# A change to a kernel

A Trainium2 kernel in raw Bass. Each change is traced through the code before it is run; then its result is given, and at the end why.

## The inputs

From the reference program:

~~~python
kernel_name = 'mk_gnn_preln_d1_gnn_r8_3a1a56'
_drawn_inputs = setup_inputs
def setup_inputs(seed: int=0):
    np.random.seed(seed)
    _w = jnp.asarray
    def _rec_inputs():
        import jax
        import jax.numpy as jnp
        _gk = jax.random.key(seed)
        x = -0.0009044 + 1 * jax.random.normal(jax.random.fold_in(_gk, 1), (12500, 32), jnp.float32)
        src = jax.random.randint(jax.random.fold_in(_gk, 2), (400000,), 0, 12500, jnp.int32)
        dst = jax.random.randint(jax.random.fold_in(_gk, 3), (400000,), 0, 12500, jnp.int32)
        _o = jnp.argsort(dst, stable=True)
        src = src[_o]
        dst = dst[_o]
        edge_attr_32 = 0.000196303 + 1.00016 * jax.random.normal(jax.random.fold_in(_gk, 11), (400000, 32), jnp.float32)
        return (x, src, dst, edge_attr_32)
    x, src, dst, edge_attr_32 = _rec_inputs()
    def _L0_gnn_setup():
        import jax, jax.numpy as jnp
        import numpy as np
        N_NODES = 6250
        N_EDGES = 100000
        X_DIM = 32
        E_DIM = 32
        HID = 64
        OUT = 32
        key = jax.random.key(seed)
        ks = jax.random.split(key, 6)
        x = jax.random.normal(ks[0], (N_NODES, X_DIM), dtype=jnp.float32)
        edge_index = jax.random.randint(ks[1], (2, N_EDGES), 0, N_NODES, dtype=jnp.int64)
        edge_attr = jax.random.normal(ks[2], (N_EDGES, E_DIM), dtype=jnp.float32)
        in_dim = 2 * X_DIM + E_DIM
        W1 = jax.random.normal(ks[3], (in_dim, HID), dtype=jnp.float32) * (1.0 / np.sqrt(in_dim))
        b1 = jnp.zeros((HID,), dtype=jnp.float32)
        W2 = jax.random.normal(ks[4], (HID, OUT), dtype=jnp.float32) * (1.0 / np.sqrt(HID))
        b2 = jnp.zeros((OUT,), dtype=jnp.float32)
        return {'x': x, 'edge_index': edge_index, 'edge_attr': edge_attr, 'W1': W1, 'b1': b1, 'W2': W2, 'b2': b2}
    _L0_gnn_all = _L0_gnn_setup()
    _L0_gnn_in = {k: v for k, v in _L0_gnn_all.items() if k in ('W1', 'b1', 'W2', 'b2')}
    del _L0_gnn_all
    return {'x': x, 'src': src, 'dst': dst, 'edge_attr_32': edge_attr_32, 'L0_gnn_W1': _L0_gnn_in['W1'], 'L0_gnn_b1': _L0_gnn_in['b1'], 'L0_gnn_W2': _L0_gnn_in['W2'], 'L0_gnn_b2': _L0_gnn_in['b2']}
def setup_inputs(seed=0):
    import zlib
    import numpy as np
    out = dict(_drawn_inputs(seed))
    spreads = {'L0_gnn_b1': (0.0, 0.1), 'L0_gnn_b2': (0.0, 0.1)}
    factors = {}
    for name, (base, spread) in spreads.items():
        noise = np.random.default_rng([zlib.crc32(name.encode()), seed]).standard_normal(out[name].shape)
        drawn = base * np.exp(spread * noise) if base else spread * noise
        out[name] = jnp.asarray(drawn.astype(out[name].dtype))
    for name, factor in factors.items():
        out[name] = (out[name] * factor).astype(out[name].dtype)
    return out
~~~

## The kernel

This version passes the check below. Parts that the changes do not touch are left out, as marked.

~~~python
from contextlib import ExitStack
import concourse.bass as bass
from concourse import mybir
F32, BF16, I32, U32 = mybir.dt.float32, mybir.dt.bfloat16, mybir.dt.int32, mybir.dt.uint32
ALU = mybir.AluOpType
ACT = mybir.ActivationFunctionType
AX_X = mybir.AxisListType.X
N, E, F, HID = 12500, 400000, 32, 64
EPS = 1e-5
P = 128
A = 4
R = 4
BLK = P * R
G = -(-E // (A * BLK))
while (E - G * BLK) % (A - 1):
    G += 1
LEN = G * BLK
S = (E - LEN) // (A - 1)
assert 0 < S <= LEN and (A - 1) * S + LEN == E
PN, NJ = 125, 100
assert PN * NJ == N
EP = E // PN
SEARCH = 640
BLOCKS = E // SEARCH
assert BLOCKS * SEARCH == E
HB = 5
NHB = NJ // HB
SLOTS = 4
PEEL = SLOTS + 1
assert (G - PEEL) % SLOTS == 0
TG = 32
NT = -(-G // TG)
ZCOL = 2000
ZDMAS = E * F // (P * ZCOL)
assert ZDMAS * P * ZCOL == E * F
D = 16
def value_or_none(v):
    return None if isinstance(v, int) and v <= 0 else v
def wait(eng, sem, v):
    if value_or_none(v) is not None:
        eng.wait_ge(sem, v)
def over_groups(eng, step):
    for g in range(PEEL):
        step(g, g % SLOTS)
    with eng.Fori(0, (G - PEEL) // SLOTS) as i:
        for k in range(SLOTS):
            step(i * SLOTS + (PEEL + k), (PEEL + k) % SLOTS)
def build(nc, x, src, dst, edge_attr, W1, b1, W2, b2, out):
    ctx = ExitStack()
    with ctx:
        def sb(name, shape, dt=F32):
            return ctx.enter_context(nc.sbuf_tensor(name, shape, dt))
        def bank(name):
            return ctx.enter_context(nc.psum_tensor(name, [P, 512], F32))
        def sem(name):
            return ctx.enter_context(nc.semaphore(name))
        h_dram = nc.dram_tensor("h_dram", [N, F], F32, kind="Internal").ap()
        dst_dram = nc.dram_tensor("dst_dram", [BLOCKS, SEARCH], F32, kind="Internal").ap()
        same_dram = nc.dram_tensor("same_dram", [E], BF16, kind="Internal").ap()
        first_rows = nc.dram_tensor("first_rows", [E + N, F], F32, kind="Internal").ap()
        run_max = nc.dram_tensor("run_max", [A * LEN + 1, F], F32, kind="Internal").ap()
        x_sb = sb("x_sb", [PN, NJ, F])
        h_sb = sb("h_sb", [PN, NJ, F])
        work = sb("work", [PN, 2 * HB * SEARCH])
        centred = work[:, 0:NJ * F].rearrange("p (j f) -> p j f", f=F)
        squared = work[:, NJ * F:2 * NJ * F].rearrange("p (j f) -> p j f", f=F)
        block_rows = work[:, :].rearrange("p (s k e) -> p s k e", s=2, k=HB)
        out_sb = work[:, 0:NJ * F].rearrange("p (j f) -> p j f", f=F)
        mean = sb("mean", [PN, NJ])
        var = sb("var", [PN, NJ])
        std = sb("std", [PN, NJ])
        rstd = sb("rstd", [PN, NJ])
        node_i = sb("node_i", [PN, NJ], I32)
        node = sb("node", [PN, NJ])
        coarse = sb("coarse", [PN, NJ])
        fine = sb("fine", [PN, NJ])
        block = sb("block", [PN, NJ])
        first = sb("first", [PN, NJ])
        nxt = sb("nxt", [PN, NJ])
        empty = sb("empty", [PN, NJ])
        tmp = sb("tmp", [PN, NJ])
        scatter_at = sb("scatter_at", [PN, NJ])
        last = sb("last", [PN, NJ])
        gather_at = sb("gather_at", [PN, NJ])
        junk = sb("junk", [PN, 2, SEARCH])
        ends_i = sb("ends_i", [1, BLOCKS], I32)
        ends_f = sb("ends_f", [1, BLOCKS])
        ends = sb("ends", [PN, BLOCKS])
        search_ix = sb("search_ix", [PN, 2 * HB], U32)
# ... lines 90 to 98 left out
        at_start = sb("at_start", [PN, A - 1, NJ])
        carry = sb("carry", [PN, A - 1, F])
        dst_i = sb("dst_i", [PN, EP], I32)
        dst_f = dst_i[:, :].bitcast(F32)
        before = sb("before", [PN, 1])
        before_i = sb("before_i", [PN, 1], I32)
        same = sb("same", [PN, EP], BF16)
        src_i = sb("src_i", [P, NT, BLK], I32)
        src_f = src_i[:, :, :].bitcast(F32)
        src_ix = sb("src_ix", [P, NT * TG, A, R], U32)
        zeros = sb("zeros", [P, ZCOL])
        ident = sb("ident", [P, P])
        ones = sb("ones", [1, PN])
        spread = sb("spread", [A, A, F], BF16)
# ... lines 113 to 120 left out
        first_at_r = sb("first_at_r", [P, 2, R, A, F])
# ... lines 122 to 124 left out
        ea_t = sb("ea_t", [P, 2, BLK])
        src_t = sb("src_t", [P, 2, BLK])
        dst_t = sb("dst_t", [P, 2, BLK])
        hid = sb("hid", [P, 2, 2, BLK])
        v_t = sb("v_t", [P, 2, BLK])
        max_t = sb("max_t", [P, 2, BLK])
        max_out = sb("max_out", [P, 2, A, R, F])
        ps_same, ps_ea, ps_src, ps_first = bank("ps_same"), bank("ps_ea"), bank("ps_src"), bank("ps_first")
        ps_hid = [bank("ps_hid0"), bank("ps_hid1")]
        ps_v, ps_back = bank("ps_v"), bank("ps_back")
        x_loaded, dst_loaded, ends_loaded, src_loaded = sem("x_loaded"), sem("dst_loaded"), sem("ends_loaded"), sem("src_loaded")
        weights_loaded, starts_loaded = sem("weights_loaded"), sem("starts_loaded")
        h_written, dst_written, same_written, rows_cleared = sem("h_written"), sem("dst_written"), sem("same_written"), sem("rows_cleared")
        zero_row_written, start_rows_read, start_rows_written = sem("zero_row_written"), sem("start_rows_read"), sem("start_rows_written")
        next_shifted = sem("next_shifted")
        zeros_made, consts_made, idents_made, src_padded = sem("zeros_made"), sem("consts_made"), sem("idents_made"), sem("src_padded")
        ln_step, std_made, h_made = sem("ln_step"), sem("std_made"), sem("h_made")
        dst_ready, same_made, ends_ready, ends_bcast, ends_copied = sem("dst_ready"), sem("same_made"), sem("ends_ready"), sem("ends_bcast"), sem("ends_copied")
        src_ready, src_turned, src_placed = sem("src_ready"), sem("src_turned"), sem("src_placed")
        coarse_done, search_staged, fine_done = sem("coarse_done"), sem("search_staged"), sem("fine_done")
        blocks_read = [sem("blocks_read0"), sem("blocks_read1")]
        place_step, first_made = sem("place_step"), sem("first_made")
        scatter_staged = sem("scatter_staged")
# ... lines 148 to 153 left out
        first_ordered, ea_ordered = sem("first_ordered"), sem("ea_ordered")
        same_spread, first_turned, ea_turned, srcs_turned = sem("same_spread"), sem("first_turned"), sem("ea_turned"), sem("srcs_turned")
        same_copied, ea_copied, src_copied, first_placed, dst_filled = sem("same_copied"), sem("ea_copied"), sem("src_copied"), sem("first_placed"), sem("dst_filled")
        hid_summed = [sem("hid_summed0"), sem("hid_summed1")]
# ... lines 158 to 162 left out
        def by_group(t):
            return bass.AP(t.tensor, 0, [[R * F, P], [S * F, A], [BLK * F, G], [1, R * F]])
# ... lines 165 to 167 left out
        max_view = run_max[0:A * LEN, :].rearrange("(a g p r) f -> p a g (r f)", a=A, g=G, p=P)
        dst_flat = dst.rearrange("(p e) -> p e", p=PN)
        block_ = ctx.enter_context(nc.Block())
        @block_.sync
        def _(sp):
            sp.dma_start(x_sb[:, :, :], x.rearrange("(p j) f -> p j f", p=PN)).then_inc(x_loaded, D)
            sp.dma_start(dst_i[:, :], dst_flat).then_inc(dst_loaded, D)
            sp.dma_start(before_i[1:PN, :], dst_flat[0:PN - 1, EP - 1:EP],
                         allow_slow_non_contiguous=True).then_inc(dst_loaded, D)
            sp.dma_start(ends_i[:, :], dst.rearrange("(o b e) -> o b e", o=1, e=SEARCH)[:, :, SEARCH - 1],
                         allow_slow_non_contiguous=True).then_inc(ends_loaded, D)
            sp.wait_ge(src_padded, 1)
            full = G // TG
            for a in range(A):
                sp.dma_start(src_i[a * TG:(a + 1) * TG, 0:full, :],
                             src[a * S:a * S + full * TG * BLK].rearrange("(t g e) -> g t e", g=TG, e=BLK)).then_inc(src_loaded, D)
                sp.dma_start(src_i[a * TG:a * TG + G - full * TG, full, :],
                             src[a * S + full * TG * BLK:a * S + LEN].rearrange("(g e) -> g e", e=BLK)).then_inc(src_loaded, D)
            sp.dma_start(start_ix[:, :], bass.AP(dst.tensor, 0, [[S, A], [1, 1]]).bitcast(U32),
                         allow_slow_non_contiguous=True).then_inc(starts_loaded, D)
            sp.dma_start(start_i[:, :], bass.AP(dst.tensor, S, [[0, PN], [S, A - 1]]),
                         allow_slow_non_contiguous=True).then_inc(starts_loaded, D)
            sp.wait_ge(consts_made, 4)
            for a in range(A):
# ... lines 192 to 195 left out
                sp.dma_start(w2_blk[a * HID:(a + 1) * HID, a, :], W2).then_inc(weights_loaded, D)
                sp.dma_start(b1_col[a * HID:(a + 1) * HID, :], b1.rearrange("(f o) -> f o", o=1)).then_inc(weights_loaded, D)
            sp.wait_ge(h_made, 1)
            sp.dma_start(h_dram.rearrange("(p j) f -> p j f", p=PN), h_sb[:, :, :]).then_inc(h_written, D)
            sp.wait_ge(dst_ready, 2)
            sp.dma_start(dst_dram.rearrange("b e -> (b e)").rearrange("(p e) -> p e", p=PN), dst_f).then_inc(dst_written, D)
            sp.wait_ge(same_made, 3)
            sp.dma_start(same_dram.rearrange("(p e) -> p e", p=PN), same[:, :]).then_inc(same_written, D)
            sp.dma_start(run_max[A * LEN:A * LEN + 1, :], zeros[0:1, 0:F]).then_inc(zero_row_written, D)
            sp.wait_ge(rows_cleared, D * ZDMAS)
            sp.wait_ge(start_rows_read, D)
            sp.dma_start(bass.AP(first_rows.tensor, 0, [[S * F, A], [1, F]]), start_rows[:, :]).then_inc(start_rows_written, D)
            sp.wait_ge(first_made, 3)
            sp.dma_start(nxt[0:PN - 1, NJ - 1:NJ], first[1:PN, 0:1], allow_slow_non_contiguous=True).then_inc(next_shifted, D)
            sp.wait_ge(same_written, D)
            def store(g, par):
                sp.wait_ge(max_copied, g + 1)
                sp.dma_start(max_view[:, :, bass.ds(g, 1), :].rearrange("p a o e -> p (a o) e"),
                             max_out[:, par, :, :, :].rearrange("p a r f -> p a (r f)")).then_inc(max_stored[par], D)
            def step(g, slot):
                wait(sp, ea_ordered, g - SLOTS + 1)
                sp.dma_start(ea_in[:, slot, :, :], ea_view[:, :, bass.ds(g, 1), :].rearrange("p a o e -> p (a o) e")).then_inc(ea_loaded[slot], D)
                wait(sp, same_spread, g - SLOTS + 1)
                sp.dma_start(same_in[:, slot, :], same_view[:, bass.ds(g, 1), :].rearrange("a o e -> a (o e)")).then_inc(same_loaded[slot], D)
                if isinstance(g, int) and g == 0:
                    for s in scattered:
                        sp.wait_ge(s, D * HB * NHB // 2)
                wait(sp, first_ordered, g - SLOTS + 1)
                sp.dma_start(first_in[:, slot, :, :], first_view[:, :, bass.ds(g, 1), :].rearrange("p a o e -> p (a o) e")).then_inc(first_loaded[slot], D)
                if not isinstance(g, int) or g >= PEEL:
                    store(g - PEEL, (slot - PEEL) % 2)
# ... lines 227 to 232 left out
            with sp.Fori(0, NHB // 2) as i:
                sp.wait_ge(final_done, i * 2 + 2)
                cols = bass.ds(i * (2 * HB), 2 * HB)
                sp.dma_start(out.rearrange("(p j) f -> p j f", p=PN)[:, cols, :], out_sb[:, cols, :]).then_inc(out_written, D)
            sp.wait_ge(out_written, D * NHB // 2)
        @block_.gpsimd
        def _(pool):
            pool.memset(zeros[:, :], 0.0).then_inc(zeros_made, 1)
            pool.memset(src_i[:, NT - 1, :], 0).then_inc(src_padded, 1)
            pool.memset(ident[:, :], 0.0).then_inc(consts_made, 1)
            pool.memset(spread[:, :, :], 0.0).then_inc(consts_made, 1)
            pool.memset(w1_blk[:, :, :, :], 0.0).then_inc(consts_made, 1)
            pool.memset(w2_blk[:, :, :], 0.0).then_inc(consts_made, 1)
            pool.memset(ones[:, :], 1.0).then_inc(idents_made, 1)
            pool.memset(before[:, :], -1.0).then_inc(idents_made, 1)
            pool.iota(node_i[:, :], pattern=[[1, NJ]], base=0, channel_multiplier=NJ).then_inc(idents_made, 1)
            pool.wait_ge(consts_made, 4)
            pool.affine_select(out=ident[:, :], in_=ident[:, :], compare_op=ALU.not_equal, fill=1.0,
                               base=0, pattern=[[-1, P]], channel_multiplier=1).then_inc(idents_made, 1)
            pool.affine_select(out=spread[:, :, :], in_=spread[:, :, :], compare_op=ALU.not_equal, fill=1.0,
                               base=0, pattern=[[-1, A], [0, F]], channel_multiplier=1).then_inc(idents_made, 1)
# ... lines 254 to 261 left out
                            in_offset=bass.IndirectOffsetOnAxis(ap=ix_ring[:, slot, a * R + r:a * R + r + 1], axis=0),
                        ).then_inc(src_gathered[slot], D)
            pool.wait_ge(starts_loaded, 2 * D)
            pool.wait_ge(h_written, D)
            pool.indirect_dma_start(out=start_rows[:, :], out_offset=None, in_=h_dram[:, :],
                                    in_offset=bass.IndirectOffsetOnAxis(ap=start_ix[:, 0:1], axis=0)).then_inc(start_rows_read, D)
            for g in range(SLOTS - 1):
                gather_group(g, g)
            def read_blocks(hb, half):
                pool.wait_ge(search_staged, hb + 1)
                pool.sem_inc(gathers_begun, 1)
                for k in range(HB):
                    pool.indirect_dma_start(
                        out=block_rows[:, half, k, :], out_offset=None, in_=dst_dram[:, :],
                        in_offset=bass.IndirectOffsetOnAxis(ap=search_ix[:, half * HB + k:half * HB + k + 1], axis=0),
                    ).then_inc(blocks_read[half], D)
            pool.wait_ge(dst_written, D)
            for half in range(2):
                read_blocks(half, half)
            with pool.Fori(1, NHB // 2) as i:
# ... lines 282 to 311 left out
                        ).then_inc(max_gathered[half], D)
        @block_.scalar
        def _(act):
            act.wait_ge(zeros_made, 1)
            cleared = first_rows[0:E, :].rearrange("n f -> (n f)").rearrange("(z p c) -> z p c", p=P, c=ZCOL)
            for z in range(ZDMAS):
                act.dma_start(cleared[z], zeros[:, :]).then_inc(rows_cleared, D)
            act.wait_ge(src_loaded, 2 * A * D)
            for t in range(NT):
                nc.scalar.copy(src_f[:, t, :], src_i[:, t, :]).then_inc(src_ready, 1)
            def place_src(t):
                act.wait_ge(src_turned, t + 1)
                bk = (ps_same, ps_ea)[t % 2]
                nc.scalar.copy(src_ix[:, t * TG:(t + 1) * TG, :, :],
                               bk[:, :].rearrange("p (r a g) -> p g a r", r=R, a=A)).then_inc(src_placed, 1)
            def stage_ix(g, slot, gathered):
                if gathered is not None:
                    act.wait_ge(src_gathered[slot], gathered)
                nc.scalar.copy(ix_ring[:, slot, :],
                               src_ix[:, bass.ds(g, 1), :, :].rearrange("p o a r -> p (o a r)")).then_inc(ix_staged, 1)
            place_src(0)
            act.wait_ge(src_placed, 1)
            for g in range(SLOTS):
                stage_ix(g, g, None)
            act.wait_ge(ln_step, 7)
            nc.scalar.activation(std[:, :], var[:, :], ACT.Sqrt).then_inc(std_made, 1)
            for t in range(1, NT):
                place_src(t)
            act.wait_ge(ends_bcast, 1)
            nc.scalar.copy(ends[:, 0:500], ps_src[0:PN, 0:500]).then_inc(ends_copied, 1)
            nc.scalar.copy(ends[:, 500:BLOCKS], ps_first[0:PN, 0:BLOCKS - 500]).then_inc(ends_copied, 1)
            act.wait_ge(src_placed, NT)
            act.wait_ge(weights_loaded, D * (4 * A + 4))
            def finish(g, par):
                act.wait_ge(v_summed, g + 1)
                wait(act, max_scanned, g - 1)
                nc.scalar.activation(v_t[:, par, :], ps_v[:, :], ACT.Identity, bias=b2_col[:, 0:1]).then_inc(v_copied, 1)
# ... lines 349 to 355 left out
            def step(g, slot, stored, landed):
                par = slot % 2
                order_rows(g, slot, landed)
                act.wait_ge(same_spread, g + 1)
                wait(act, max_scanned, g - 1)
                nc.scalar.copy(same_t[:, par, :], ps_same[:, :]).then_inc(same_copied, 1)
                act.wait_ge(ea_turned, g + 1)
                wait(act, hid_summed[1], g - 1)
                nc.scalar.copy(ea_t[:, par, :].rearrange("p (q r) -> p q r", r=R),
                               ps_ea[:, :].rearrange("p (r q) -> p q r", r=R)).then_inc(ea_copied, 1)
                if not isinstance(g, int) or g >= 1:
                    finish(g - 1, 1 - par)
                act.wait_ge(hid_summed[0], g + 1)
                wait(act, v_summed, g - 1)
                nc.scalar.activation(hid[:, par, 0, :], ps_hid[0][:, :], ACT.Relu, bias=b1_col[:, 0:1]).then_inc(hid_made[0], 1)
                if not isinstance(g, int) or g >= 1:
                    hand_out(g - 1, 1 - par, stored)
            def hand_out(g, par, stored):
                act.wait_ge(max_turned, g + 1)
                wait(act, max_stored[par], stored)
                nc.scalar.copy(max_out[:, par, :, :, :],
                               ps_back[:, :].rearrange("p (r a f) -> p a r f", r=R, a=A)).then_inc(max_copied, 1)
# ... lines 378 to 388 left out
            hand_out(G - 1, (G - 1) % 2, D * ((G - 1) // 2))
        @block_.tensor
        def _(pe):
            pe.wait_ge(idents_made, 5)
            for t in range(NT):
                pe.wait_ge(src_ready, t + 1)
                wait(pe, src_placed, t - 1)
                bk = (ps_same, ps_ea)[t % 2]
                for r in range(R):
                    mm = nc.tensor.transpose(bk[:, r * P:(r + 1) * P], src_f[:, t, r:BLK:R], ident[:, :])
                mm.then_inc(src_turned, 1)
            pe.wait_ge(ends_ready, 1)
            nc.tensor.matmul(ps_src[0:PN, 0:500], ones[0:1, :], ends_f[0:1, 0:500], start=True, stop=True)
            nc.tensor.matmul(ps_first[0:PN, 0:BLOCKS - 500], ones[0:1, :], ends_f[0:1, 500:BLOCKS],
                             start=True, stop=True).then_inc(ends_bcast, 1)
            pe.wait_ge(ends_copied, 2)
            pe.wait_ge(src_placed, NT)
            pe.wait_ge(weights_loaded, D * (4 * A + 4))
            def turn(bk, tile, buf):
                for r in range(R):
                    mm = nc.tensor.transpose(bk[:, r * P:(r + 1) * P],
                                             tile[:, buf, r, :, :].rearrange("p a f -> p (a f)"), ident[:, :])
                return mm
            def inputs(g, slot, landed):
                pe.wait_ge(same_loaded[slot], landed(D))
                wait(pe, same_copied, g)
                nc.tensor.matmul(ps_same[:, :], spread[:, :, :].rearrange("k a f -> k (a f)"), same_in[:, slot, :],
                                 start=True, stop=True).then_inc(same_spread, 1)
                pe.wait_ge(first_ordered, g + 1)
                wait(pe, dst_filled, g)
                turn(ps_first, first_at_r, slot % 2).then_inc(first_turned, 1)
                pe.wait_ge(ea_ordered, g + 1)
                wait(pe, ea_copied, g)
                turn(ps_ea, ea_at_r, slot % 2).then_inc(ea_turned, 1)
                pe.wait_ge(src_gathered[slot], landed(D * A * R))
                wait(pe, src_copied, g)
                turn(ps_src, src_in, slot).then_inc(srcs_turned, 1)
            def layer_one(g, par):
                pe.wait_ge(dst_filled, g + 1)
                pe.wait_ge(ea_copied, g + 1)
                pe.wait_ge(src_copied, g + 1)
                for q in range(2):
                    wait(pe, hid_made[q], g)
                    rows = slice(q * 2 * F, (q + 1) * 2 * F)
                    for n, (part, t) in enumerate(((1, dst_t), (2, ea_t), (0, src_t))):
                        mm = nc.tensor.matmul(ps_hid[q][:, :], w1_blk[rows, part, :, :].rearrange("k a h -> k (a h)"),
                                              t[rows, par, :], start=(n == 0), stop=(n == 2))
                    mm.then_inc(hid_summed[q], 1)
            def layer_two(g, par):
                wait(pe, v_copied, g)
# ... lines 439 to 449 left out
            def step(g, slot, landed):
                par = slot % 2
                inputs(g, slot, landed)
                if not isinstance(g, int) or g >= 1:
                    layer_two(g - 1, 1 - par)
                layer_one(g, par)
                if not isinstance(g, int) or g >= 1:
                    turn_back(g - 1, 1 - par)
# ... lines 458 to 465 left out
        @block_.vector
        def _(dve):
            V = nc.vector
            dve.wait_ge(x_loaded, D)
            V.tensor_reduce(mean[:, :], x_sb[:, :, :], AX_X, ALU.add).then_inc(ln_step, 1)
            dve.wait_ge(ln_step, 1)
            V.tensor_scalar(mean[:, :], mean[:, :], 1.0 / F, None, ALU.mult).then_inc(ln_step, 1)
            dve.wait_ge(ln_step, 2)
            V.tensor_tensor(centred, x_sb[:, :, :], mean[:, :].unsqueeze(2).broadcast_to([PN, NJ, F]), ALU.subtract).then_inc(ln_step, 1)
# ... lines 475 to 483 left out
            V.scalar_tensor_tensor(out=h_sb[:, :, :], in0=centred, scalar=0.0,
                                   in1=rstd[:, :].unsqueeze(2).broadcast_to([PN, NJ, F]),
                                   op0=ALU.max, op1=ALU.mult).then_inc(h_made, 1)
            dve.wait_ge(ends_loaded, D)
            V.tensor_copy(ends_f[:, :], ends_i[:, :]).then_inc(ends_ready, 1)
            dve.wait_ge(idents_made, 5)
            dve.wait_ge(dst_loaded, 2 * D)
            V.tensor_copy(dst_f, dst_i[:, :]).then_inc(dst_ready, 1)
            V.tensor_copy(node[:, :], node_i[:, :]).then_inc(dst_ready, 1)
            V.memset(before_i[0:1, :], -1).then_inc(same_made, 1)
            dve.wait_ge(same_made, 1)
            V.tensor_copy(before[:, :], before_i[:, :]).then_inc(same_made, 1)
            dve.wait_ge(dst_ready, 2)
            V.tensor_tensor(same[:, 1:EP], dst_f[:, 1:EP], dst_f[:, 0:EP - 1], ALU.is_equal)
            dve.wait_ge(same_made, 2)
            V.tensor_tensor(same[:, 0:1], dst_f[:, 0:1], before[:, :], ALU.is_equal).then_inc(same_made, 1)
            dve.wait_ge(ends_copied, 2)
            def count_blocks(j, buf):
                wait(dve, coarse_done, j - 1)
                V.tensor_scalar(junk[:, buf, 0:BLOCKS], ends[:, :], node[:, bass.ds(j, 1)], None, ALU.is_lt, ALU.add,
                                accum_out=coarse[:, bass.ds(j, 1)]).then_inc(coarse_done, 1)
            count_blocks(0, 0)
            count_blocks(1, 1)
            with dve.Fori(1, NJ // 2) as i:
                for buf in range(2):
                    count_blocks(i * 2 + buf, buf)
            dve.wait_ge(coarse_done, NJ)
            V.tensor_scalar(block[:, :], coarse[:, :], float(BLOCKS - 1), None, ALU.min).then_inc(coarse_done, 1)
            dve.wait_ge(coarse_done, NJ + 1)
            def stage_search(hb, half):
                V.tensor_copy(search_ix[:, half * HB:(half + 1) * HB],
                              block[:, bass.ds(hb * HB, HB)]).then_inc(search_staged, 1)
            def count_below(hb, half, landed):
                dve.wait_ge(blocks_read[half], landed)
                for k in range(HB):
                    col = bass.ds(hb * HB + k, 1)
                    if k >= 2:
                        dve.wait_ge(fine_done, hb * HB + (k - 1))
                    V.tensor_scalar(junk[:, k % 2, :], block_rows[:, half, k, :], node[:, col], None, ALU.is_lt, ALU.add,
                                    accum_out=fine[:, col]).then_inc(fine_done, 1)
                dve.wait_ge(fine_done, hb * HB + HB)
# ... lines 525 to 529 left out
                    stage_search(i * 2 + (half + 2), half)
            for half in range(2):
                count_below(NHB - 2 + half, half, D * HB * NHB // 2)
            V.scalar_tensor_tensor(out=first[:, :], in0=block[:, :], scalar=float(SEARCH), in1=fine[:, :],
                                   op0=ALU.mult, op1=ALU.add).then_inc(first_made, 1)
            V.memset(nxt[:, NJ - 1:NJ], float(E)).then_inc(first_made, 1)
            dve.wait_ge(first_made, 2)
            V.tensor_copy(nxt[:, 0:NJ - 1], first[:, 1:NJ]).then_inc(first_made, 1)
# ... lines 538 to 547 left out
            def stage_scatter(hb, half, landed):
                if landed is not None:
                    dve.wait_ge(scattered[half], landed)
                V.tensor_copy(scatter_ix[:, half * HB:(half + 1) * HB], scatter_at[:, bass.ds(hb * HB, HB)]).then_inc(place_step, 1)
                V.tensor_copy(scatter_h[:, half, :, :], h_sb[:, bass.ds(hb * HB, HB), :]).then_inc(scatter_staged, 1)
# ... lines 553 to 581 left out
            def scan_max(g, par):
                dve.wait_ge(v_copied, g + 1)
                dve.wait_ge(same_copied, g + 1)
                wait(dve, max_turned, g - 1)
                wait(dve, max_scanned, g)
                V.tensor_tensor_scan(max_t[:, par, :], same_t[:, par, :], v_t[:, par, :],
                                     0.0 if isinstance(g, int) and g == 0 else max_t[:, 1 - par, BLK - 1:BLK],
                                     ALU.mult, ALU.max).then_inc(max_scanned, 1)
            def by_edge(bk):
                return bk[:, :].rearrange("p (r q) -> p q r", r=R)
            def step(g, slot):
                par = slot % 2
                dve.wait_ge(first_turned, g + 1)
                wait(dve, hid_summed[1], g - 1)
                V.tensor_copy(dst_t[:, par, :].rearrange("p (q r) -> p q r", r=R), by_edge(ps_first)).then_inc(first_placed, 1)
                dve.wait_ge(first_placed, g + 1)
                dve.wait_ge(same_copied, g + 1)
                wait(dve, dst_filled, g)
                V.tensor_tensor_scan(dst_t[:, par, :], same_t[:, par, :], dst_t[:, par, :],
                                     0.0 if isinstance(g, int) and g == 0 else dst_t[:, 1 - par, BLK - 1:BLK],
                                     ALU.mult, ALU.max).then_inc(dst_filled, 1)
                dve.wait_ge(srcs_turned, g + 1)
                V.tensor_copy(src_t[:, par, :].rearrange("p (q r) -> p q r", r=R), by_edge(ps_src)).then_inc(src_copied, 1)
                if not isinstance(g, int) or g >= 1:
                    scan_max(g - 1, 1 - par)
                dve.wait_ge(hid_summed[1], g + 1)
                wait(dve, v_summed, g - 1)
                V.tensor_scalar(hid[:, par, 1, :], ps_hid[1][:, :], b1_col[:, 0:1], 0.0, ALU.add, ALU.max).then_inc(hid_made[1], 1)
            dve.wait_ge(weights_loaded, D * (4 * A + 4))
            over_groups(dve, step)
            scan_max(G - 1, (G - 1) % 2)
            def stage_gather(hb, half):
                V.tensor_copy(gather_ix[:, half * HB:(half + 1) * HB], gather_at[:, bass.ds(hb * HB, HB)]).then_inc(gather_staged, 1)
            STEPS = 2 * A
# ... lines 616 to 642 left out
_INS = ['x', 'src', 'dst', 'edge_attr_32', 'L0_gnn_W1', 'L0_gnn_b1', 'L0_gnn_W2', 'L0_gnn_b2']
_OUTS = [((N, F), 'float32')]
def kernel(**inputs):
# ... lines 646 to 651 left out
    for name in _INS:
        a = _np.ascontiguousarray(inputs[name])
        arrays[f"in_{name}_dram"] = a
        args.append(nc.dram_tensor(f"in_{name}_dram", a.shape, _mybir.dt.from_np(a.dtype), kind="ExternalInput").ap())
    for i, (shape, dtype) in enumerate(_OUTS):
        dt = _mybir.dt.from_np(_np.dtype(dtype))
        args.append(nc.dram_tensor(f"out_{i}_dram", shape, dt, kind="ExternalOutput").ap())
# ... lines 659 to 663 left out
~~~

## The check

Each version is built for the chip and then run in the instruction-level simulator with its race detector on. The run must end, and the outputs must be finite and agree with the reference within bounds. A version can fail by a data race, a semaphore race, a deadlock, NaN or inf, wrong values, a read of memory that it has not written, or a refusal by the build. The simulator fills memory that was never written with NaN and refuses most reads of bytes that still belong to an earlier tile. The race detector takes semaphore waits and drains, with what follows from them, as order. Queue order serves between TensorE's matmuls and transposes, except in the row-tile case below; on another engine it does not order a compute instruction's write after an earlier compute instruction's read, whatever the distance. It also counts as data races, when nothing orders them, two engines on one PSUM bank and 32-partition quadrant, reads included; two matmuls from different row tiles of one tiling mode into one bank and quadrant; and two Pool instructions in which different Q7 cores both read or both write the same 16 partitions, the cores being counted from each operand's start partition. A wait on an engine's compute instruction covers its earlier compute instructions. Most reads of SBUF or PSUM bytes last written under another tensor's name are refused, padding included.

## Change 1, to the kernel above

~~~diff
--- before.py
+++ after.py
@@ -1,7 +1,7 @@
 from contextlib import ExitStack
 import concourse.bass as bass
 from concourse import mybir
-F32, BF16, I32, U32 = mybir.dt.float32, mybir.dt.bfloat16, mybir.dt.int32, mybir.dt.uint32
+F32, BF16, I16, I32, U32 = mybir.dt.float32, mybir.dt.bfloat16, mybir.dt.int16, mybir.dt.int32, mybir.dt.uint32
 ALU = mybir.AluOpType
 ACT = mybir.ActivationFunctionType
 AX_X = mybir.AxisListType.X
@@ -55,16 +55,16 @@
         def sem(name):
             return ctx.enter_context(nc.semaphore(name))
         h_dram = nc.dram_tensor("h_dram", [N, F], F32, kind="Internal").ap()
-        dst_dram = nc.dram_tensor("dst_dram", [BLOCKS, SEARCH], F32, kind="Internal").ap()
+        dst_dram = nc.dram_tensor("dst_dram", [BLOCKS, SEARCH], I16, kind="Internal").ap()
         same_dram = nc.dram_tensor("same_dram", [E], BF16, kind="Internal").ap()
         first_rows = nc.dram_tensor("first_rows", [E + N, F], F32, kind="Internal").ap()
         run_max = nc.dram_tensor("run_max", [A * LEN + 1, F], F32, kind="Internal").ap()
         x_sb = sb("x_sb", [PN, NJ, F])
         h_sb = sb("h_sb", [PN, NJ, F])
-        work = sb("work", [PN, 2 * HB * SEARCH])
+        work = sb("work", [PN, 2 * NJ * F])
         centred = work[:, 0:NJ * F].rearrange("p (j f) -> p j f", f=F)
         squared = work[:, NJ * F:2 * NJ * F].rearrange("p (j f) -> p j f", f=F)
-        block_rows = work[:, :].rearrange("p (s k e) -> p s k e", s=2, k=HB)
+        block_rows = work[:, 0:HB * SEARCH].bitcast(I16).rearrange("p (s k e) -> p s k e", s=2, k=HB)
         out_sb = work[:, 0:NJ * F].rearrange("p (j f) -> p j f", f=F)
         mean = sb("mean", [PN, NJ])
         var = sb("var", [PN, NJ])
@@ -72,8 +72,10 @@
         rstd = sb("rstd", [PN, NJ])
         node_i = sb("node_i", [PN, NJ], I32)
         node = sb("node", [PN, NJ])
+        below_node = sb("below_node", [PN, NJ])
         coarse = sb("coarse", [PN, NJ])
         fine = sb("fine", [PN, NJ])
+        ended = sb("ended", [PN, NJ])
         block = sb("block", [PN, NJ])
         first = sb("first", [PN, NJ])
         nxt = sb("nxt", [PN, NJ])
@@ -82,7 +84,8 @@
         scatter_at = sb("scatter_at", [PN, NJ])
         last = sb("last", [PN, NJ])
         gather_at = sb("gather_at", [PN, NJ])
-        junk = sb("junk", [PN, 2, SEARCH])
+        junk = sb("junk", [PN, 2, SEARCH], I16)
+        signs = sb("signs", [PN, 2, BLOCKS], BF16)
         ends_i = sb("ends_i", [1, BLOCKS], I32)
         ends_f = sb("ends_f", [1, BLOCKS])
         ends = sb("ends", [PN, BLOCKS])
@@ -99,14 +102,12 @@
         at_start = sb("at_start", [PN, A - 1, NJ])
         carry = sb("carry", [PN, A - 1, F])
         dst_i = sb("dst_i", [PN, EP], I32)
-        dst_f = dst_i[:, :].bitcast(F32)
-        before = sb("before", [PN, 1])
+        dst_16 = sb("dst_16", [PN, EP], I16)
         before_i = sb("before_i", [PN, 1], I32)
         same = sb("same", [PN, EP], BF16)
         src_i = sb("src_i", [P, NT, BLK], I32)
         src_f = src_i[:, :, :].bitcast(F32)
         src_ix = sb("src_ix", [P, NT * TG, A, R], U32)
-        zeros = sb("zeros", [P, ZCOL])
         ident = sb("ident", [P, P])
         ones = sb("ones", [1, PN])
         spread = sb("spread", [A, A, F], BF16)
@@ -126,6 +127,7 @@
         src_t = sb("src_t", [P, 2, BLK])
         dst_t = sb("dst_t", [P, 2, BLK])
         hid = sb("hid", [P, 2, 2, BLK])
+        zeros = hid[:, :, :, :].rearrange("p b q e -> p (b q e)")[:, 0:ZCOL]
         v_t = sb("v_t", [P, 2, BLK])
         max_t = sb("max_t", [P, 2, BLK])
         max_out = sb("max_out", [P, 2, A, R, F])
@@ -139,8 +141,10 @@
         next_shifted = sem("next_shifted")
         zeros_made, consts_made, idents_made, src_padded = sem("zeros_made"), sem("consts_made"), sem("idents_made"), sem("src_padded")
         ln_step, std_made, h_made = sem("ln_step"), sem("std_made"), sem("h_made")
+        node_ready = sem("node_ready")
         dst_ready, same_made, ends_ready, ends_bcast, ends_copied = sem("dst_ready"), sem("same_made"), sem("ends_ready"), sem("ends_bcast"), sem("ends_copied")
         src_ready, src_turned, src_placed = sem("src_ready"), sem("src_turned"), sem("src_placed")
+        block_made = sem("block_made")
         coarse_done, search_staged, fine_done = sem("coarse_done"), sem("search_staged"), sem("fine_done")
         blocks_read = [sem("blocks_read0"), sem("blocks_read1")]
         place_step, first_made = sem("place_step"), sem("first_made")
@@ -168,14 +172,13 @@
         max_view = run_max[0:A * LEN, :].rearrange("(a g p r) f -> p a g (r f)", a=A, g=G, p=P)
         dst_flat = dst.rearrange("(p e) -> p e", p=PN)
         block_ = ctx.enter_context(nc.Block())
+        def halves(eng, to, fr, sem_):
+            cut = PN // 16 * 16
+            for lo, hi in ((0, cut), (cut, PN)):
+                eng.dma_start(to[lo:hi], fr[lo:hi]).then_inc(sem_, D)
         @block_.sync
         def _(sp):
-            sp.dma_start(x_sb[:, :, :], x.rearrange("(p j) f -> p j f", p=PN)).then_inc(x_loaded, D)
-            sp.dma_start(dst_i[:, :], dst_flat).then_inc(dst_loaded, D)
-            sp.dma_start(before_i[1:PN, :], dst_flat[0:PN - 1, EP - 1:EP],
-                         allow_slow_non_contiguous=True).then_inc(dst_loaded, D)
-            sp.dma_start(ends_i[:, :], dst.rearrange("(o b e) -> o b e", o=1, e=SEARCH)[:, :, SEARCH - 1],
-                         allow_slow_non_contiguous=True).then_inc(ends_loaded, D)
+            halves(sp, x_sb, x.rearrange("(p j) f -> p j f", p=PN), x_loaded)
             sp.wait_ge(src_padded, 1)
             full = G // TG
             for a in range(A):
@@ -183,6 +186,11 @@
                              src[a * S:a * S + full * TG * BLK].rearrange("(t g e) -> g t e", g=TG, e=BLK)).then_inc(src_loaded, D)
                 sp.dma_start(src_i[a * TG:a * TG + G - full * TG, full, :],
                              src[a * S + full * TG * BLK:a * S + LEN].rearrange("(g e) -> g e", e=BLK)).then_inc(src_loaded, D)
+            sp.dma_start(ends_i[:, :], dst.rearrange("(o b e) -> o b e", o=1, e=SEARCH)[:, :, SEARCH - 1],
+                         allow_slow_non_contiguous=True).then_inc(ends_loaded, D)
+            halves(sp, dst_i, dst_flat, dst_loaded)
+            sp.dma_start(before_i[1:PN, :], dst_flat[0:PN - 1, EP - 1:EP],
+                         allow_slow_non_contiguous=True).then_inc(dst_loaded, D)
             sp.dma_start(start_ix[:, :], bass.AP(dst.tensor, 0, [[S, A], [1, 1]]).bitcast(U32),
                          allow_slow_non_contiguous=True).then_inc(starts_loaded, D)
             sp.dma_start(start_i[:, :], bass.AP(dst.tensor, S, [[0, PN], [S, A - 1]]),
@@ -196,18 +204,22 @@
                 sp.dma_start(w2_blk[a * HID:(a + 1) * HID, a, :], W2).then_inc(weights_loaded, D)
                 sp.dma_start(b1_col[a * HID:(a + 1) * HID, :], b1.rearrange("(f o) -> f o", o=1)).then_inc(weights_loaded, D)
             sp.wait_ge(h_made, 1)
-            sp.dma_start(h_dram.rearrange("(p j) f -> p j f", p=PN), h_sb[:, :, :]).then_inc(h_written, D)
-            sp.wait_ge(dst_ready, 2)
-            sp.dma_start(dst_dram.rearrange("b e -> (b e)").rearrange("(p e) -> p e", p=PN), dst_f).then_inc(dst_written, D)
+            halves(sp, h_dram.rearrange("(p j) f -> p j f", p=PN), h_sb, h_written)
+            sp.wait_ge(dst_ready, 1)
+            halves(sp, dst_dram.rearrange("b e -> (b e)").rearrange("(p e) -> p e", p=PN), dst_16, dst_written)
             sp.wait_ge(same_made, 3)
-            sp.dma_start(same_dram.rearrange("(p e) -> p e", p=PN), same[:, :]).then_inc(same_written, D)
+            halves(sp, same_dram.rearrange("(p e) -> p e", p=PN), same, same_written)
             sp.dma_start(run_max[A * LEN:A * LEN + 1, :], zeros[0:1, 0:F]).then_inc(zero_row_written, D)
+            sp.wait_ge(zeros_made, 1)
+            cleared = first_rows[0:E, :].rearrange("n f -> (n f)").rearrange("(z p c) -> z p c", p=P, c=ZCOL)
+            for z in range(ZDMAS):
+                sp.dma_start(cleared[z], zeros[:, :]).then_inc(rows_cleared, D)
             sp.wait_ge(rows_cleared, D * ZDMAS)
             sp.wait_ge(start_rows_read, D)
             sp.dma_start(bass.AP(first_rows.tensor, 0, [[S * F, A], [1, F]]), start_rows[:, :]).then_inc(start_rows_written, D)
             sp.wait_ge(first_made, 3)
             sp.dma_start(nxt[0:PN - 1, NJ - 1:NJ], first[1:PN, 0:1], allow_slow_non_contiguous=True).then_inc(next_shifted, D)
-            sp.wait_ge(same_written, D)
+            sp.wait_ge(same_written, 2 * D)
             def store(g, par):
                 sp.wait_ge(max_copied, g + 1)
                 sp.dma_start(max_view[:, :, bass.ds(g, 1), :].rearrange("p a o e -> p (a o) e"),
@@ -237,14 +249,13 @@
             sp.wait_ge(out_written, D * NHB // 2)
         @block_.gpsimd
         def _(pool):
+            pool.memset(src_i[:, NT - 1, :], 0).then_inc(src_padded, 1)
             pool.memset(zeros[:, :], 0.0).then_inc(zeros_made, 1)
-            pool.memset(src_i[:, NT - 1, :], 0).then_inc(src_padded, 1)
             pool.memset(ident[:, :], 0.0).then_inc(consts_made, 1)
             pool.memset(spread[:, :, :], 0.0).then_inc(consts_made, 1)
             pool.memset(w1_blk[:, :, :, :], 0.0).then_inc(consts_made, 1)
             pool.memset(w2_blk[:, :, :], 0.0).then_inc(consts_made, 1)
             pool.memset(ones[:, :], 1.0).then_inc(idents_made, 1)
-            pool.memset(before[:, :], -1.0).then_inc(idents_made, 1)
             pool.iota(node_i[:, :], pattern=[[1, NJ]], base=0, channel_multiplier=NJ).then_inc(idents_made, 1)
             pool.wait_ge(consts_made, 4)
             pool.affine_select(out=ident[:, :], in_=ident[:, :], compare_op=ALU.not_equal, fill=1.0,
@@ -262,7 +273,7 @@
                             in_offset=bass.IndirectOffsetOnAxis(ap=ix_ring[:, slot, a * R + r:a * R + r + 1], axis=0),
                         ).then_inc(src_gathered[slot], D)
             pool.wait_ge(starts_loaded, 2 * D)
-            pool.wait_ge(h_written, D)
+            pool.wait_ge(h_written, 2 * D)
             pool.indirect_dma_start(out=start_rows[:, :], out_offset=None, in_=h_dram[:, :],
                                     in_offset=bass.IndirectOffsetOnAxis(ap=start_ix[:, 0:1], axis=0)).then_inc(start_rows_read, D)
             for g in range(SLOTS - 1):
@@ -275,7 +286,7 @@
                         out=block_rows[:, half, k, :], out_offset=None, in_=dst_dram[:, :],
                         in_offset=bass.IndirectOffsetOnAxis(ap=search_ix[:, half * HB + k:half * HB + k + 1], axis=0),
                     ).then_inc(blocks_read[half], D)
-            pool.wait_ge(dst_written, D)
+            pool.wait_ge(dst_written, 2 * D)
             for half in range(2):
                 read_blocks(half, half)
             with pool.Fori(1, NHB // 2) as i:
@@ -312,10 +323,6 @@
                         ).then_inc(max_gathered[half], D)
         @block_.scalar
         def _(act):
-            act.wait_ge(zeros_made, 1)
-            cleared = first_rows[0:E, :].rearrange("n f -> (n f)").rearrange("(z p c) -> z p c", p=P, c=ZCOL)
-            for z in range(ZDMAS):
-                act.dma_start(cleared[z], zeros[:, :]).then_inc(rows_cleared, D)
             act.wait_ge(src_loaded, 2 * A * D)
             for t in range(NT):
                 nc.scalar.copy(src_f[:, t, :], src_i[:, t, :]).then_inc(src_ready, 1)
@@ -333,13 +340,26 @@
             act.wait_ge(src_placed, 1)
             for g in range(SLOTS):
                 stage_ix(g, g, None)
+            act.wait_ge(ends_bcast, 1)
+            nc.scalar.copy(ends[:, 0:500], ps_src[0:PN, 0:500]).then_inc(ends_copied, 1)
+            nc.scalar.copy(ends[:, 500:BLOCKS], ps_first[0:PN, 0:BLOCKS - 500]).then_inc(ends_copied, 1)
+            act.wait_ge(dst_loaded, 3 * D)
+            nc.scalar.copy(dst_16[:, :], dst_i[:, :]).then_inc(dst_ready, 1)
             act.wait_ge(ln_step, 7)
             nc.scalar.activation(std[:, :], var[:, :], ACT.Sqrt).then_inc(std_made, 1)
             for t in range(1, NT):
                 place_src(t)
-            act.wait_ge(ends_bcast, 1)
-            nc.scalar.copy(ends[:, 0:500], ps_src[0:PN, 0:500]).then_inc(ends_copied, 1)
-            nc.scalar.copy(ends[:, 500:BLOCKS], ps_first[0:PN, 0:BLOCKS - 500]).then_inc(ends_copied, 1)
+            def count_blocks(j, buf):
+                wait(act, coarse_done, j - 1)
+                nc.scalar.activation(signs[:, buf, :], ends[:, :], ACT.Sign, bias=below_node[:, bass.ds(j, 1)], scale=-1.0,
+                                     accum_out=coarse[:, bass.ds(j, 1)]).then_inc(coarse_done, 1)
+            act.wait_ge(node_ready, 2)
+            act.wait_ge(ends_copied, 2)
+            count_blocks(0, 0)
+            count_blocks(1, 1)
+            with act.Fori(1, NJ // 2) as i:
+                for buf in range(2):
+                    count_blocks(i * 2 + buf, buf)
             act.wait_ge(src_placed, NT)
             act.wait_ge(weights_loaded, D * (4 * A + 4))
             def finish(g, par):
@@ -389,7 +409,12 @@
             hand_out(G - 1, (G - 1) % 2, D * ((G - 1) // 2))
         @block_.tensor
         def _(pe):
-            pe.wait_ge(idents_made, 5)
+            def spread_ends():
+                pe.wait_ge(ends_ready, 1)
+                nc.tensor.matmul(ps_src[0:PN, 0:500], ones[0:1, :], ends_f[0:1, 0:500], start=True, stop=True)
+                nc.tensor.matmul(ps_first[0:PN, 0:BLOCKS - 500], ones[0:1, :], ends_f[0:1, 500:BLOCKS],
+                                 start=True, stop=True).then_inc(ends_bcast, 1)
+            pe.wait_ge(idents_made, 4)
             for t in range(NT):
                 pe.wait_ge(src_ready, t + 1)
                 wait(pe, src_placed, t - 1)
@@ -397,10 +422,8 @@
                 for r in range(R):
                     mm = nc.tensor.transpose(bk[:, r * P:(r + 1) * P], src_f[:, t, r:BLK:R], ident[:, :])
                 mm.then_inc(src_turned, 1)
-            pe.wait_ge(ends_ready, 1)
-            nc.tensor.matmul(ps_src[0:PN, 0:500], ones[0:1, :], ends_f[0:1, 0:500], start=True, stop=True)
-            nc.tensor.matmul(ps_first[0:PN, 0:BLOCKS - 500], ones[0:1, :], ends_f[0:1, 500:BLOCKS],
-                             start=True, stop=True).then_inc(ends_bcast, 1)
+                if t == 1:
+                    spread_ends()
             pe.wait_ge(ends_copied, 2)
             pe.wait_ge(src_placed, NT)
             pe.wait_ge(weights_loaded, D * (4 * A + 4))
@@ -414,23 +437,21 @@
                 wait(pe, same_copied, g)
                 nc.tensor.matmul(ps_same[:, :], spread[:, :, :].rearrange("k a f -> k (a f)"), same_in[:, slot, :],
                                  start=True, stop=True).then_inc(same_spread, 1)
-                pe.wait_ge(first_ordered, g + 1)
-                wait(pe, dst_filled, g)
-                turn(ps_first, first_at_r, slot % 2).then_inc(first_turned, 1)
                 pe.wait_ge(ea_ordered, g + 1)
                 wait(pe, ea_copied, g)
                 turn(ps_ea, ea_at_r, slot % 2).then_inc(ea_turned, 1)
                 pe.wait_ge(src_gathered[slot], landed(D * A * R))
                 wait(pe, src_copied, g)
                 turn(ps_src, src_in, slot).then_inc(srcs_turned, 1)
+                pe.wait_ge(first_ordered, g + 1)
+                wait(pe, dst_filled, g)
+                turn(ps_first, first_at_r, slot % 2).then_inc(first_turned, 1)
             def layer_one(g, par):
-                pe.wait_ge(dst_filled, g + 1)
-                pe.wait_ge(ea_copied, g + 1)
-                pe.wait_ge(src_copied, g + 1)
                 for q in range(2):
                     wait(pe, hid_made[q], g)
                     rows = slice(q * 2 * F, (q + 1) * 2 * F)
-                    for n, (part, t) in enumerate(((1, dst_t), (2, ea_t), (0, src_t))):
+                    for n, (part, t, ready) in enumerate(((2, ea_t, ea_copied), (0, src_t, src_copied), (1, dst_t, dst_filled))):
+                        pe.wait_ge(ready, g + 1)
                         mm = nc.tensor.matmul(ps_hid[q][:, :], w1_blk[rows, part, :, :].rearrange("k a h -> k (a h)"),
                                               t[rows, par, :], start=(n == 0), stop=(n == 2))
                     mm.then_inc(hid_summed[q], 1)
@@ -466,7 +487,9 @@
         @block_.vector
         def _(dve):
             V = nc.vector
-            dve.wait_ge(x_loaded, D)
+            dve.wait_ge(ends_loaded, D)
+            V.tensor_copy(ends_f[:, :], ends_i[:, :]).then_inc(ends_ready, 1)
+            dve.wait_ge(x_loaded, 2 * D)
             V.tensor_reduce(mean[:, :], x_sb[:, :, :], AX_X, ALU.add).then_inc(ln_step, 1)
             dve.wait_ge(ln_step, 1)
             V.tensor_scalar(mean[:, :], mean[:, :], 1.0 / F, None, ALU.mult).then_inc(ln_step, 1)
@@ -484,35 +507,21 @@
             V.scalar_tensor_tensor(out=h_sb[:, :, :], in0=centred, scalar=0.0,
                                    in1=rstd[:, :].unsqueeze(2).broadcast_to([PN, NJ, F]),
                                    op0=ALU.max, op1=ALU.mult).then_inc(h_made, 1)
-            dve.wait_ge(ends_loaded, D)
-            V.tensor_copy(ends_f[:, :], ends_i[:, :]).then_inc(ends_ready, 1)
-            dve.wait_ge(idents_made, 5)
-            dve.wait_ge(dst_loaded, 2 * D)
-            V.tensor_copy(dst_f, dst_i[:, :]).then_inc(dst_ready, 1)
-            V.tensor_copy(node[:, :], node_i[:, :]).then_inc(dst_ready, 1)
+            dve.wait_ge(idents_made, 4)
+            V.tensor_copy(node[:, :], node_i[:, :]).then_inc(node_ready, 1)
+            dve.wait_ge(node_ready, 1)
+            V.tensor_scalar(below_node[:, :], node[:, :], -0.5, None, ALU.add).then_inc(node_ready, 1)
+            dve.wait_ge(dst_loaded, 3 * D)
             V.memset(before_i[0:1, :], -1).then_inc(same_made, 1)
+            V.tensor_tensor(same[:, 1:EP], dst_i[:, 1:EP], dst_i[:, 0:EP - 1], ALU.is_equal).then_inc(same_made, 1)
             dve.wait_ge(same_made, 1)
-            V.tensor_copy(before[:, :], before_i[:, :]).then_inc(same_made, 1)
-            dve.wait_ge(dst_ready, 2)
-            V.tensor_tensor(same[:, 1:EP], dst_f[:, 1:EP], dst_f[:, 0:EP - 1], ALU.is_equal)
-            dve.wait_ge(same_made, 2)
-            V.tensor_tensor(same[:, 0:1], dst_f[:, 0:1], before[:, :], ALU.is_equal).then_inc(same_made, 1)
-            dve.wait_ge(ends_copied, 2)
-            def count_blocks(j, buf):
-                wait(dve, coarse_done, j - 1)
-                V.tensor_scalar(junk[:, buf, 0:BLOCKS], ends[:, :], node[:, bass.ds(j, 1)], None, ALU.is_lt, ALU.add,
-                                accum_out=coarse[:, bass.ds(j, 1)]).then_inc(coarse_done, 1)
-            count_blocks(0, 0)
-            count_blocks(1, 1)
-            with dve.Fori(1, NJ // 2) as i:
-                for buf in range(2):
-                    count_blocks(i * 2 + buf, buf)
-            dve.wait_ge(coarse_done, NJ)
-            V.tensor_scalar(block[:, :], coarse[:, :], float(BLOCKS - 1), None, ALU.min).then_inc(coarse_done, 1)
-            dve.wait_ge(coarse_done, NJ + 1)
+            V.tensor_tensor(same[:, 0:1], dst_i[:, 0:1], before_i[:, :], ALU.is_equal).then_inc(same_made, 1)
             def stage_search(hb, half):
-                V.tensor_copy(search_ix[:, half * HB:(half + 1) * HB],
-                              block[:, bass.ds(hb * HB, HB)]).then_inc(search_staged, 1)
+                cols = bass.ds(hb * HB, HB)
+                dve.wait_ge(coarse_done, hb * HB + HB)
+                V.tensor_scalar(ended[:, cols], coarse[:, cols], 0.5, BLOCKS / 2, ALU.mult, ALU.add).then_inc(block_made, 1)
+                dve.wait_ge(block_made, hb + 1)
+                V.tensor_scalar(search_ix[:, half * HB:(half + 1) * HB], ended[:, cols], float(BLOCKS - 1), None, ALU.min).then_inc(search_staged, 1)
             def count_below(hb, half, landed):
                 dve.wait_ge(blocks_read[half], landed)
                 for k in range(HB):
@@ -530,6 +539,8 @@
                     stage_search(i * 2 + (half + 2), half)
             for half in range(2):
                 count_below(NHB - 2 + half, half, D * HB * NHB // 2)
+            V.tensor_scalar(block[:, :], ended[:, :], float(BLOCKS - 1), None, ALU.min).then_inc(block_made, 1)
+            dve.wait_ge(block_made, NHB + 1)
             V.scalar_tensor_tensor(out=first[:, :], in0=block[:, :], scalar=float(SEARCH), in1=fine[:, :],
                                    op0=ALU.mult, op1=ALU.add).then_inc(first_made, 1)
             V.memset(nxt[:, NJ - 1:NJ], float(E)).then_inc(first_made, 1)
@@ -591,6 +602,9 @@
                 return bk[:, :].rearrange("p (r q) -> p q r", r=R)
             def step(g, slot):
                 par = slot % 2
+                wait(dve, hid_summed[1], g - 1)
+                dve.wait_ge(srcs_turned, g + 1)
+                V.tensor_copy(src_t[:, par, :].rearrange("p (q r) -> p q r", r=R), by_edge(ps_src)).then_inc(src_copied, 1)
                 dve.wait_ge(first_turned, g + 1)
                 wait(dve, hid_summed[1], g - 1)
                 V.tensor_copy(dst_t[:, par, :].rearrange("p (q r) -> p q r", r=R), by_edge(ps_first)).then_inc(first_placed, 1)
@@ -600,8 +614,6 @@
                 V.tensor_tensor_scan(dst_t[:, par, :], same_t[:, par, :], dst_t[:, par, :],
                                      0.0 if isinstance(g, int) and g == 0 else dst_t[:, 1 - par, BLK - 1:BLK],
                                      ALU.mult, ALU.max).then_inc(dst_filled, 1)
-                dve.wait_ge(srcs_turned, g + 1)
-                V.tensor_copy(src_t[:, par, :].rearrange("p (q r) -> p q r", r=R), by_edge(ps_src)).then_inc(src_copied, 1)
                 if not isinstance(g, int) or g >= 1:
                     scan_max(g - 1, 1 - par)
                 dve.wait_ge(hid_summed[1], g + 1)
~~~

### Trace

1. The hunks, in order.
 - `I16` is added; `dst_dram` becomes int16; `work` is resized; `block_rows` becomes an int16 view.
 - `below_node`, `ended`, `signs`, `dst_16` are new; `junk` becomes int16; `dst_f`, `before` and the old `zeros` go; `zeros` becomes a view of `hid`.
 - `node_ready`, `block_made` are new semaphores; `halves` splits DMAs at partition 112.
 - SP: loads reordered, split counts, 50 clearing DMAs moved in from ACT.
 - Pool: memset order, one `idents_made` increment fewer, waits of 2*D.
 - ACT: copies `ends` earlier, makes `dst_16`, counts blocks with Sign.
 - PE: `spread_ends` inside the t loop, input order, matmul order in `layer_one`.
 - DVE: `ends_f` first, integer `same`, `stage_search` from `coarse`, `src_t` before `dst_t`.

2. Shapes. `work` had 2*5*640 = 6400 floats and now has 2*100*32 = 6400. `work[:, 0:3200].bitcast(I16)` gives 6400 elements, exactly 2*5*640. Node numbers reach 12499, inside int16. A block row is 1280 bytes in DRAM and SBUF alike. Space per partition falls by 8000 (`zeros`) and 2560 (`junk`), and grows by 6400 + 2500 + 800, so it shrinks.

3. Do the block gathers overwrite `centred` too early? Pool waits `search_staged`, whose increments follow the `h_sb` instruction on DVE. A wait covers DVE's earlier instructions, so the reads of `centred` are done.

4. Split counts. `x_loaded` gets 2 DMAs, waited at 2*D. `dst_loaded` gets two halves plus `before_i`, waited at 3*D by ACT and DVE. `h_written`, `dst_written` and `same_written` are each waited at 2*D. All are full totals, so no partial count passes. Partitions 0:112 and 112:125 cover 125.

5. `idents_made`: `ones`, iota and two `affine_select` make 4 with `before` gone; PE and DVE wait for 4. The old five agree with the old constant.

6. `same`. The DVE memset of `before_i[0:1]` follows `dst_loaded` 3*D, so the DMA of rows 1:125 is complete. Increments run memset 1, wide compare 2, narrow compare 3. The wait for 1 can be met first only by the memset, as DVE is in order. SP waits 3, covering both writes of `same`. The operands are integers below 2^24, which the Trainium skill's Vector engine page calls exact.

7. Counting on ACT. Sign of `-ends + node - 0.5` is +1 where end < node and -1 elsewhere, never 0. The sum is 2c - 625, and 0.5*sum + 312.5 = c, exact in fp32. At c = 0 the sum is -625 and `ended` is 0; at c = 625 it is 625 and min gives 624. `accum_out` is F32; bf16 `signs` only holds ±1. `below_node` is guarded by `node_ready` 2, `ends` by `ends_copied` 2. Trip j waits `coarse_done` j-1, so j-2, the last user of its `signs` half, is done.

8. `stage_search`: hb = 0 waits `coarse_done` 5, hb = 10 waits 55, hb = 19 waits 100. `block_made` reaches hb+1 and is waited before `ended` is read. After the search, 20 increments are in; the `block` write makes 21 = NHB+1, which is waited. `fine` still comes from an F32 accumulator; int16 `junk` holds 0 or 1. `node` is read after `node_ready` 1 was waited on DVE.

9. Could start-up deadlock? G = 197, NT = 7. PE runs t = 0 and 1 with no positive `src_placed` wait, then needs `ends_ready`, DVE's first instruction, which needs only the SP load. ACT places t = 0, waits `ends_bcast`, then `dst_loaded`, then `ln_step` 7; none depends on later ACT work. DVE needs `std_made` before `node_ready`, and ACT issues Sqrt before waiting `node_ready`. The order is acyclic. `ps_src` and `ps_first` are reused only after `ends_copied` 2.

10. Main loop. PE turns ea, src, first; DVE consumes src then first, the same order. For g = 0 the three matmuls wait 1 on `ea_copied`, `src_copied`, `dst_filled`. For g = 5, `src_t` half 1 waits `hid_summed[1]` >= 4, so group 3 is finished with it. In the last trip, g = 196, half 0 waits 195, covering group 194. Start is on ea and stop on dst, one open group per bank; q = 0 and 1 use different banks. `ps_first` and `ps_src` still wait for their copies. The left-out bodies keep their relative places.

11. `zeros` inside `hid`. Who writes before the zero-row DMA, which precedes `sp.wait_ge(zeros_made, 1)`? SP passed `consts_made` 4 earlier, and those memsets follow the `zeros` memset on Pool, so the write is covered.

12. Are reads of `zeros` finished before `hid` is overwritten? ACT writes half 0 after `hid_summed[0]` 1, which needs `dst_filled`, `first_turned`, `first_ordered` and the first-row load that SP issues after `rows_cleared` 800. The 50 clears are closed. The row DMA into `run_max[A * LEN]` signals `zero_row_written`, and no printed line waits for that before the group loop. Could it still be reading `hid[0, 0, 0, 0:32]`?

13. It is issued on SP ahead of all 50 clears. The Trainium skill's DMA page says that within one queue of one DMA engine a completed later descriptor means the earlier one has finished reading. Each clear has 128 partitions, so all 16 engines are used, and SP waits for every clear. On the machine the small read is over. Whether the race detector credits that, or a left-out line waits `zero_row_written` earlier, is not settled by the printed lines; this is the residual risk.

14. The forecast is a pass. Counts, arithmetic and loop order close. The riskiest new access is the zero-row read of `hid`, closed by `sp.wait_ge(rows_cleared, D * ZDMAS)` behind it on the same queue. If the detector ignores that read order, a data race on `hid` is the first failure.

Verdict before the run: it passes the check (chance of passing: 62 in 100).

### Result

The version passed the check.

## Why change 1 passed

A near version deadlocked:

~~~text
DeadlockException: Deadlock detected!
simulate(): machine quiescent with 35 timeline(s) still parked — deadlock:
  core 0 I-1018: parked on SemWait { wait: SyncWait { sync_type: semaphore, id: 125, ant_name: Some("ends_bcast"), wait_mode: sem_ge_imm, wait_value: Some(1), wait_reg: None }, receive_overhead_ns: 8 }
  core 0 I-1356: parked on SemWait { wait: SyncWait { sync_type: semaphore, id: 129, ant_name: Some("src_placed"), wait_mode: sem_ge_imm, wait_value: Some(2), wait_reg: None }, receive_overhead_ns: 29 }
[cut]
~~~

From that version to this one:

~~~diff
--- before.py
+++ after.py
@@ -410,4 +410,9 @@
         @block_.tensor
         def _(pe):
+            def spread_ends():
+                pe.wait_ge(ends_ready, 1)
+                nc.tensor.matmul(ps_src[0:PN, 0:500], ones[0:1, :], ends_f[0:1, 0:500], start=True, stop=True)
+                nc.tensor.matmul(ps_first[0:PN, 0:BLOCKS - 500], ones[0:1, :], ends_f[0:1, 500:BLOCKS],
+                                 start=True, stop=True).then_inc(ends_bcast, 1)
             pe.wait_ge(idents_made, 4)
             for t in range(NT):
@@ -418,8 +423,6 @@
                     mm = nc.tensor.transpose(bk[:, r * P:(r + 1) * P], src_f[:, t, r:BLK:R], ident[:, :])
                 mm.then_inc(src_turned, 1)
-            pe.wait_ge(ends_ready, 1)
-            nc.tensor.matmul(ps_src[0:PN, 0:500], ones[0:1, :], ends_f[0:1, 0:500], start=True, stop=True)
-            nc.tensor.matmul(ps_first[0:PN, 0:BLOCKS - 500], ones[0:1, :], ends_f[0:1, 500:BLOCKS],
-                             start=True, stop=True).then_inc(ends_bcast, 1)
+                if t == 1:
+                    spread_ends()
             pe.wait_ge(ends_copied, 2)
             pe.wait_ge(src_placed, NT)
~~~

The easiest place to break was the cycle between ACT and PE at start-up. The change moves `act.wait_ge(ends_bcast, 1)` ahead of `for t in range(1, NT): place_src(t)`, so ACT has placed only t = 0 when it stops there. PE waits `wait(pe, src_placed, t - 1)`: nothing for t = 0 and 1, 1 for t = 2, 2 for t = 3. NT is 7, so a `spread_ends` after the loop could never be reached.

`if t == 1: spread_ends()` keeps it right. The two matmuls come before any wait on `src_placed`; they need `ends_ready`, from DVE's first instruction, and they write `ps_src` and `ps_first`, which the transposes into `ps_same` and `ps_ea` do not use.

The near version kept the matmuls after the loop. Its message shows I-1018 parked on `ends_bcast` >= 1, likely ACT, and I-1356 on `src_placed` >= 2, likely PE at t = 3. Each waits for an increment that the other issues later. The kernel before the change had the matmuls after the loop too, but ACT placed every t before it waited for `ends_bcast`, which broke the cycle.

The rule comes from the code: each engine's stream stops at an unmet wait, and the message agrees.

On a chip. No chip run of this version is shown, and a pass in the simulator leaves that open.

The trace in hindsight. Step 9 decided it: PE runs t = 0 and 1 "with no positive `src_placed` wait", then needs only `ends_ready`, so ACT is released. It did not work out that t = 3 waits for 2, the value in the near version's message. The last step ranked the zero-row read as riskiest instead.

One word in step 1 is wrong: `work` is not resized, since step 2 itself finds 6400 floats before and after. The recount agrees: G = 197, NT = 7, NHB + 1 = 21, 50 clears giving 800.

The run settles the doubt of steps 12 and 13 only so far: the checker reported no race on the zero-row read. It does not show whether read order on the queue or a left-out wait on `zero_row_written` satisfied it. Step 10 rested partly on left-out bodies, and step 9 on left-out DVE lines before `std_made` is used.

To carry over. When a wait is moved earlier on one engine, find the instruction that signals it on the other engine and check that every wait before that instruction can be met by what the first engine has issued ahead of its moved wait, trip by trip with real values.
